# A change to a kernel

A Trainium2 kernel in raw Bass. Each change is traced through the code before it is run; then its result is given, and at the end why.

## The inputs

From the reference program:

~~~python
kernel_name = 'mk_xattn_ffn_d2_seqx_r8_412e62'
~~~

The reference program's inputs, by name, type and shape:

~~~text
x: float32 [8, 128, 256]
ctx_2048: float32 [8, 128, 256]
L0_xattn_encoding: float32 [2, 1, 1, 256, 8]
L0_xattn_Wq: float32 [128, 128]
L0_xattn_bq: float32 [128]
L0_xattn_Wk: float32 [128, 128]
L0_xattn_bk: float32 [128]
L0_xattn_Wv: float32 [128, 128]
L0_xattn_bv: float32 [128]
L0_xattn_Wm: float32 [128, 128]
L0_xattn_bm: float32 [128]
L0_ffn_router_weight: float32 [16, 256]
L0_ffn_e_bias: float32 [16]
L0_ffn_w_up: float32 [16, 256, 128]
L0_ffn_w_down: float32 [16, 128, 256]
L0_ffn_shared_up: float32 [256, 512]
L0_ffn_shared_down: float32 [512, 256]
L1_xattn_Wq: float32 [256, 256]
L1_xattn_Wk: float32 [256, 256]
L1_xattn_Wv: float32 [256, 256]
L1_ffn_W: float32 [256, 256]
L1_ffn_bias: float32 [256]
L1_ffn_rw1: float32 [64, 256]
L1_ffn_rb1: float32 [64]
L1_ffn_rw2: float32 [32, 64]
L1_ffn_rb2: float32 [32]
L1_ffn_A: float32 [16, 16, 256]
L1_ffn_B: float32 [16, 256, 16]
L1_ffn_gates: float32 [16]
~~~

## The kernel

This version passes the check below. Parts that the changes do not touch are left out, as marked.

~~~python
from contextlib import ExitStack
import numpy as np
import concourse.bass as bass
from concourse import mybir
F32 = mybir.dt.float32
BF16 = mybir.dt.bfloat16
I32 = mybir.dt.int32
ALU = mybir.AluOpType
ACT = mybir.ActivationFunctionType
AX_X = mybir.AxisListType.X
P = 128
NB = 8
D = 256
HD = 8
LN_EPS = 1e-5
RMS_EPS = 1e-6
SCALE = HD ** -0.5
TERMS = 6
ROWS = 64
MAX_ROW = 46
TERM_PARTS = ((0, 0, 0, 1, 1, 2), (0, 1, 2, 0, 1, 0))
PAIRS = 8
NE = 16
INTER = 128
SHARED = 512
NCH = NE + SHARED // INTER
TOK = NB * P
HALF = TOK // 2
RH = 64
RSQRT_GUESS = 0x5F3759DF
class Steps:
    def __init__(self, eng, sem):
        self.eng, self.sem, self.base, self.n = eng, sem, 0, 0
    def then(self, ins):
        self.n += 1
        ins.then_inc(self.sem, 1)
        self.eng.wait_ge(self.sem, self.base + self.n)
    def enter(self, i, per):
        self.start, self.per, self.base, self.n = self.base + self.n, per, self.base + self.n + i * per, 0
    def leave(self, times):
        assert self.n == self.per, self.n
        self.base, self.n = self.start + times * self.per, 0
def build(nc, t, out, phases=4):
    with ExitStack() as ctx:
        def sb(name, shape, dt=F32):
            return ctx.enter_context(nc.sbuf_tensor(name, shape, dt))
        def sem(name):
            return ctx.enter_context(nc.semaphore(name))
        psum = ctx.enter_context(nc.psum_tensor("psum", [P, 8, 512], F32))
# ... lines 50 to 55 left out
        eye16 = sb("eye16", [P, P], BF16)
        ctxb = [sb(f"ctx{i}", [P, D]) for i in range(2)]
        xn = [sb(f"xn{i}", [P, D]) for i in range(2)]
        stats = sb("stats", [P, NB, 6])
# ... lines 60 to 115 left out
        scr = nc.dram_tensor("stack_scratch", (2, 2, P * 8, D), BF16, kind="Internal").ap()
        x_in = [sem(f"x_in{i}") for i in range(2)]
        w_in = sem("w_in")
        ctx_in = [sem(f"ctx_in{i}") for i in range(2)]
        xn_ready = sem("xn_ready")
        misc_full = sem("misc_full")
        misc_free = sem("misc_free")
# ... lines 123 to 160 left out
        def misc(u):
            return psum[:, 4 + (u % 3 if u < A_END else u % 2), :]
        def exp_buf(k):
            return psum[:, 2 * (k % 2):2 * (k % 2) + 2, :]
        def pv_bank(i):
            return psum[:, 6 + i, :]
        def a_uses(spot, wm, m, pqk):
            u = [("max", spot // 2, spot % 2)] if m else []
            u += [("maxT", 1)] if spot == 2 else []
            u += [("v+wm",)] if (m or wm) and spot == 4 else []
            u += [("q",)] if pqk and spot == 9 else []
            u += [("maxT", 0)] if m and spot == 10 else []
            u += [("k",)] if pqk and spot == 12 else []
            return u
        def a_index(flags, use):
            return [x for spot in range(2 * PAIRS) for x in a_uses(spot, *flags)].index(use)
        def a_flags(b):
            return b > 0, b < NB - 1, b < NB - 3
        def count(uses, steps, flags, b):
            return sum(len(uses(spot, *flags(b))) for spot in range(2 * steps))
        PROLOGUE = [("cb", 0), ("k", 0), ("q", 0), ("v", 0), ("k", 1), ("q", 1), ("k", 2), ("q", 2)]
        FIRST = 2
        FIRST_MAX = list(range(13)) + [None] + list(range(13, 2 * PAIRS))
        N_PRO = len(PROLOGUE) + len(FIRST_MAX)
        PER_A = count(a_uses, PAIRS, a_flags, 1)
        assert PER_A % 3 == 0 and all(a_flags(b) == a_flags(1) for b in range(1, 5))
        def first_use(start, uses, steps, flags, b):
            if isinstance(b, int):
                return start + sum(count(uses, steps, flags, x) for x in range(b))
            per = count(uses, steps, flags, 1)
            return start + count(uses, steps, flags, 0) - per + per * b
        def a_base(b):
            return first_use(N_PRO, a_uses, PAIRS, a_flags, b)
        A_END = a_base(NB)
        CHUNK = NCH // 4
        FFN_IN = 16 * (2 * 4 + 2)
        B_EARLY = 6
        B_USES = ([("xT", b) for b in range(B_EARLY)] + [("wm",), ("lgT", 0)]
                  + [("xT", b) for b in range(B_EARLY, NB)] + [("lgT", 1), ("lg",)])
        BLOCKS = list(range(NE, NCH)) + list(range(NE))
        N_SHARED = NCH - NE
        GROUPS = 1 + NE
        B_END = A_END + len(B_USES)
        C_PRO = [("xT", 0), ("cT", 0), ("qk", 0), ("v", 0), ("qkT", 0), ("xT", 1), ("cT", 1), ("qk", 1), ("xT", 2),
                 ("qkT", 1), ("cT", 2), ("qk", 2)]
        C_AFTER = 4
        C_STEPS = 4
        AHEAD = {"v": 1, "o": -1, "xT": 3, "cT": 3, "qk": 3, "qkT": 2}
        D_EARLY = {(5, 6): ("dxT", 0), (5, 7): ("dxT", 1), (6, 1): ("dxT", 2), (6, 2): ("dxT", 3),
                   (6, 6): ("dh", 0), (7, 3): ("dlg", 0)}
        def c_uses(spot, o, m, t, pqk, late):
            u = [("v",)] if m and spot == 0 else []
            u += [("qkT",)] if t and spot == 3 else []
            u += [("o",)] if o and spot == 4 else []
            u += [("xT",)] if pqk and spot == 5 else []
            u += [("cT",)] if pqk and spot == 5 else []
            u += [("qk",)] if pqk and spot == 7 else []
            u += [D_EARLY[late, spot]] if (late, spot) in D_EARLY else []
            return u
        def c_flags(b):
            return b > 0, b < NB - 1, b < NB - 2, b < NB - 3, b * (b > 4)
        def c_index(flags, use):
            return [x for spot in range(2 * C_STEPS) for x in c_uses(spot, *flags)].index(use)
        PER_C = count(c_uses, C_STEPS, c_flags, 1)
        C_FIRST = B_END + len(C_PRO)
        def c_base(b):
            return first_use(C_FIRST, c_uses, C_STEPS, c_flags, b)
        C_END = c_base(NB)
        D_USES = [("o",), ("dxT", 4), ("dxT", 5), ("dxT", 6), ("dxT", 7), ("dh", 1), ("dlg", 1)]
        def d_index(use):
            return C_END + D_USES.index(use)
        def y_banks(y):
            return psum[:, 2:4, :] if y % 2 == 0 else psum[:, 6:8, :]
        def add_factors(eng):
            eng.tensor_tensor(qk[:], rope_ab[:, 0], rope_ab[:, 1], ALU.add).then_inc(qk_ready, 1)
        def take_rest(eng, par):
            eng.tensor_tensor(qk_rest[:], qk[:], parts[par][:, :, 0, :], ALU.subtract).then_inc(rest_done, 1)
        def take_third(eng, par):
            eng.tensor_tensor(parts[par][:, :, 2, :], qk_rest[:], parts[par][:, :, 1, :], ALU.subtract
                              ).then_inc(lo_done, 1)
        block = ctx.enter_context(nc.Block())
        @block.sync
        def _(sp):
            def by_channel(par, ten, first, n):
                return scr[par, ten].rearrange("(c t) n -> c t n", t=8)[:, first:first + n, :]
            x_rows = t["x"].rearrange("b p d -> p b d")
            sp.dma_start(xall[:, 0:FIRST, :], x_rows[:, 0:FIRST, :]).then_inc(x_in[0], 16)
            sp.dma_start(ctxb[0][:], t["ctx"][0]).then_inc(ctx_in[0], 16)
            sp.dma_start(wa[:], t["wa"].rearrange("p (w c) -> p w c", w=6)).then_inc(w_in, 16)
            sp.dma_start(cols[:], t["cols"]).then_inc(w_in, 16)
# ... lines 251 to 253 left out
            sp.dma_start(xall[:, FIRST:NB, :], x_rows[:, FIRST:NB, :]).then_inc(x_in[1], 16)
            sp.dma_start(ctxb[1][:], t["ctx"][1]).then_inc(ctx_in[1], 16)
            sp.wait_ge(fill_set, 1)
            for ten in range(2):
                for par in range(2):
                    sp.dma_start(by_channel(par, ten, TERMS, 2), fill[:, ten]).then_inc(fill_out, 16)
            def parts_to_dram(b0, i):
                par, nth = b0 % 2, b0 // 2 + i
                sp.wait_ge(lo_done, b0 + 2 * i + 1)
                if b0 >= 2:
                    for half in range(2):
                        sp.wait_ge(stack_in[par][half], nth * 48)
                src = parts[par]
                for part, (first, n) in enumerate(((0, 3), (3, 2), (5, 1))):
                    sp.dma_start(by_channel(par, 0, first, n), src[:, 0, part:part + 1, :].broadcast_to((P, n, D))
                                 ).then_inc(parts_out[par], 16)
                for first, n in ((0, 3), (3, 2), (5, 1)):
                    sp.dma_start(by_channel(par, 1, first, n), src[:, 1, 0:n, :]).then_inc(parts_out[par], 16)
            def stack_from_dram(b0, i, half):
                par, nth = b0 % 2, b0 // 2 + i
                sp.wait_ge(parts_out[par], nth * 96 + 96)
                src = [scr[par, ten].rearrange("(k r) n -> r k n", r=P)[:, 4 * half:4 * half + 4, :] for ten in range(2)]
                sp.dma_start(qstk[par][:, 4 * half:4 * half + 4, :], src[0]).then_inc(stack_in[par][half], 16)
                for s in range(2):
                    rows = slice(ROWS * s, ROWS * s + ROWS)
                    sp.dma_start(kstk[par][rows, s, 4 * half:4 * half + 4, :], src[1][rows]
                                 ).then_inc(stack_in[par][half], 16)
            def max_rows(ready, par, half):
                sp.wait_ge(misc_free, ready)
                sp.dma_start(qstk[par][MAX_ROW:MAX_ROW + 41:8, 4 * half:4 * half + 4, :],
                             mT[:, half, :]).then_inc(mrow_in[half], 16)
            def inner_weights(first):
                e = bass.ds(first, CHUNK)
                sp.dma_start(wup[:, :, e, :], t["wup"][:, :, e, :]).then_inc(ffn_in, 16)
                sp.dma_start(wdn[:, e, :], t["wdn"][:, e, :]).then_inc(ffn_in, 16)
            sp.wait_ge(fill_out, 64)
            sp.wait_ge(init, 2)
            sp.wait_ge(misc_free, PROLOGUE.index(("v", 0)) + 1)
            sp.dma_start(ctxb[0][:], t["ctx"][2]).then_inc(ctx_in[0], 16)
            for b in range(2):
                parts_to_dram(b, 0)
                for half in range(2):
                    stack_from_dram(b, 0, half)
            max_rows(len(PROLOGUE) + FIRST_MAX.index(None) + 1, 0, 0)
            def slot(b0, i, shape):
                b = b0 + 2 * i
                wm, m, pqk = flags = a_flags(shape)
                max_rows(a_base(b) + a_index(flags, ("maxT", 1)) + 1, b0 % 2, 1)
                if pqk:
                    sp.wait_ge(misc_free, a_base(b) + a_index(flags, ("v+wm",)) + 1)
                    sp.dma_start(ctxb[(b0 + 1) % 2][:], t["ctx"][b + 3]).then_inc(ctx_in[(b0 + 1) % 2], 16)
                if shape < NB - 2:
                    parts_to_dram(b0 + 2, i)
                    sp.wait_ge(st_full, b * PAIRS + 4)
                    stack_from_dram(b0 + 2, i, 0)
                if m:
                    max_rows(a_base(b) + a_index(flags, ("maxT", 0)) + 1, (b0 + 1) % 2, 0)
                if shape == 1:
                    inner_weights(CHUNK * (b - 1))
                if shape < NB - 2:
                    sp.wait_ge(st_full, b * PAIRS + 8)
                    stack_from_dram(b0 + 2, i, 1)
            slot(0, 0, 0)
            with sp.Fori(0, 2) as i:
                for b0 in (1, 2):
                    slot(b0, i, 1)
            slot(5, 0, 5)
            for dst, name in ((wr, "wr"), (rows, "rows")):
                sp.dma_start(dst[:], t[name]).then_inc(ffn_in, 16)
            slot(6, 0, 6)
            slot(7, 0, 7)
            for dst, name in ((wc[:], "wc"), (wd[:], "wd"), (wb[:], "wb"), (w1[:], "w1"), (w2[:], "w2"),
                              (nrb1[:, 0:1], "rb1")):
                sp.dma_start(dst, t[name]).then_inc(w2_in, 16)
            if phases <= 2:
                sp.wait_ge(misc_free, A_END)
                if phases == 2:
                    sp.wait_ge(y_free, 2 * GROUPS)
                sp.dma_start(out.rearrange("b p d -> p b d"), xall[:]).then_inc(out_done, 16)
                sp.wait_ge(out_done, 16)
                return
            for b in range(2):
                sp.wait_ge(misc_free, a_base(5 + b) + a_index(a_flags(5 + b), ("v+wm",)) + 1)
                sp.dma_start(ctxb[b][:], t["ctx"][b]).then_inc(ctx_in[b], 16)
            sp.wait_ge(misc_free, B_END + C_PRO.index(("cT", 0)) + 1)
            sp.dma_start(ctxb[0][:], t["ctx"][2]).then_inc(ctx_in[0], 16)
            for b in range(2):
                parts_to_dram(NB + b, 0)
                for half in range(2):
                    stack_from_dram(NB + b, 0, half)
            def slot_c(b0, i, shape):
                b = b0 + 2 * i
                o, m, t2, pqk, late = c_flags(shape)
                if pqk:
                    sp.wait_ge(misc_free, B_END + C_PRO.index(("cT", 1)) + 1 if shape == 0 else c_base(b))
                    sp.dma_start(ctxb[(b0 + 1) % 2][:], t["ctx"][b + 3]).then_inc(ctx_in[(b0 + 1) % 2], 16)
                if t2:
                    parts_to_dram(NB + b0 + 2, i)
                    sp.wait_ge(st_full, NB * PAIRS + b * C_STEPS + 4)
                    for half in range(2):
                        stack_from_dram(NB + b0 + 2, i, half)
            slot_c(0, 0, 0)
            with sp.Fori(0, 2) as i:
                for b0 in (1, 2):
                    slot_c(b0, i, 1)
            slot_c(5, 0, 5)
            if phases == 3:
                sp.wait_ge(misc_free, C_END)
                sp.dma_start(out.rearrange("b p d -> p b d"), xall[:]).then_inc(out_done, 16)
                sp.wait_ge(out_done, 16)
                return
            for b in range(NB):
                sp.wait_ge(result, b + 1)
                sp.dma_start(out[b], xall[:, b, :]).then_inc(out_done, 16)
            sp.wait_ge(out_done, 16 * NB)
        @block.tensor
        def _(pe):
            def project(par, w, bank):
                src = xn[par] if w == 0 else ctxb[par]
                for r in range(2):
                    last = nc.tensor.matmul(bank[:, r * D:(r + 1) * D], wa[:, w + r, :], src[:],
                                            start=True, stop=True)
                last.then_inc(misc_full, 1)
            def values(par, bank):
                for mb in range(2):
                    last = nc.tensor.matmul(bank[:, mb * P:(mb + 1) * P], ctxb[par][:, mb * P:(mb + 1) * P],
                                            wa[:, 4, :], start=True, stop=True)
                return last
            def max_scores(par, pair, s, bank):
                for nb in range(2):
                    last = nc.tensor.matmul(bank[:, nb * D:(nb + 1) * D],
                                            qstk[par][:, pair, nb * P:(nb + 1) * P], kstk[par][:, s, pair, :],
                                            start=True, stop=True)
                last.then_inc(misc_full, 1)
            def max_transpose(half, bank):
                o = bank.bitcast(BF16)
                for nb in range(2):
                    last = nc.tensor.transpose(o[0:24, nb * P:(nb + 1) * P],
                                               mpart[:, half, nb, :], eye16[:])
                last.then_inc(misc_full, 1)
            def scores(b, par, k, first=False):
                if not first:
                    pe.wait_ge(exp_done, b * PAIRS + k)
                if k % 4 == 0:
                    pe.wait_ge(mrow_in[k // 4], 16 * (b + 1))
                for s in range(2):
                    for mb in range(2):
                        last = nc.tensor.matmul(exp_buf(k)[:, s, mb * D:(mb + 1) * D],
                                                kstk[par][:, s, k, mb * P:(mb + 1) * P], qstk[par][:, k, :],
                                                start=True, stop=True)
                last.then_inc(st_full, 1)
            def pv(b, par, k):
                pe.wait_ge(exp_done, b * PAIRS + k + 2)
                if k % 4 == 0:
                    pe.wait_ge(pv_free, 2 * b + 2 + k // 4)
                for s in range(2):
                    j, g = 2 * (k % 2) + s, k // 2
                    for mb in range(2):
                        last = nc.tensor.matmul(
                            pv_bank(1)[32 * j:32 * j + 32, (g % 2) * D:(g % 2 + 1) * D],
                            vt[par][:, mb, 2 * k + s, :],
                            prob[k % 2][:, (2 * s + mb) * D:(2 * s + mb + 1) * D],
                            start=(mb == 0), stop=(mb == 1))
                last.then_inc(pv_done, 1)
            def output(bank):
                return nc.tensor.matmul(bank, wa[:, 5, :], o3[:], start=True, stop=True)
            pe.wait_ge(w_in, 16 * 6)
            nc.tensor.matmul(misc(0)[:, 0:1], wa[:, 5, :], cols[:, 4:5], start=True, stop=True).then_inc(misc_full, 1)
            for u, (kind, b) in list(enumerate(PROLOGUE))[1:]:
                if u > 2:
                    pe.wait_ge(misc_free, u - 2)
                if kind == "q":
                    pe.wait_ge(xn_ready, b + 1)
                    project(b % 2, 0, misc(u))
                elif kind == "k":
                    pe.wait_ge(ctx_in[b % 2], 16 + 16 * (b // 2))
                    project(b % 2, 2, misc(u))
                else:
                    values(0, misc(u)).then_inc(misc_full, 1)
            u = len(PROLOGUE)
            pe.wait_ge(init, 2)
# ... lines 435 to 445 left out
            def slot(b0, i, shape):
                b = b0 + 2 * i
                wm, m, pqk = flags = a_flags(shape)
                par, other = b0 % 2, (b0 + 1) % 2
                n = 0
                for spot in range(2 * PAIRS):
# ... lines 452 to 458 left out
                    for use in a_uses(spot, *flags):
# ... lines 460 to 468 left out
                        elif use[0] == "k":
                            pe.wait_ge(ctx_in[other], 16 * ((b0 + 3) // 2 + i + 1))
                            project(other, 2, bank)
                        elif use[0] == "maxT":
# ... lines 473 to 490 left out
            def transposes(blocks, bank):
                for n, blk in enumerate(blocks):
                    last = nc.tensor.transpose(bank[:, n * P:(n + 1) * P], blk, eye[:])
                last.then_inc(misc_full, 1)
            def up(c, g):
                n = c * NCH + g
                if n >= 2:
                    pe.wait_ge(relu_done, n - 1)
                elif n == 0:
                    pe.wait_ge(misc_free, A_END + 4)
                for f in range(2):
                    last = nc.tensor.matmul(psum[:, n % 2, :], wup[:, f, BLOCKS[g], :],
                                            xnT[:, f, c * HALF:(c + 1) * HALF], start=(f == 0), stop=(f == 1))
                last.then_inc(h_full, 1)
# ... lines 505 to 576 left out
            def c_use(kind, b, par, bank, u):
                if kind == "xT":
                    pe.wait_ge(xn_ready, 2 * NB + b + 1)
                    transposes([xn[par][:, f * P:(f + 1) * P] for f in range(2)], bank)
                elif kind == "cT":
                    transposes([ctxb[par][:, f * P:(f + 1) * P] for f in range(2)], bank)
                elif kind == "qk":
                    pe.wait_ge(misc_free, u)
                    for ten, src in enumerate((xT1, ctxT[par])):
                        for f in range(2):
                            last = nc.tensor.matmul(bank[:, ten * D:(ten + 1) * D], src[:, f, :],
                                                    wc[:, f, ten * D:(ten + 1) * D], start=(f == 0), stop=(f == 1))
                    last.then_inc(misc_full, 1)
                elif kind == "qkT":
                    transposes([qkn[:, ten, f * P:(f + 1) * P] for ten in range(2) for f in range(2)], bank)
                elif kind == "v":
                    for f in range(2):
                        last = nc.tensor.matmul(bank[:, 0:D], ctxT[par][:, f, :], wc[:, f, 2 * D:3 * D],
                                                start=(f == 0), stop=(f == 1))
                    last.then_inc(misc_full, 1)
                else:
                    pe.wait_ge(o3_ready, NB + b + 1)
                    transposes([o3[:, f * P:(f + 1) * P] for f in range(2)], bank)
# ... lines 600 to 626 left out
            for g in range(NCH):
# ... lines 628 to 630 left out
                n = g - C_AFTER
                if 0 <= n < len(C_PRO):
                    kind, b = C_PRO[n]
                    u = B_END + n
                    pe.wait_ge(misc_free, u - 1)
                    if kind == "cT":
                        pe.wait_ge(ctx_in[b % 2], 16 * (5 + b // 2))
                    c_use(kind, b, b % 2, misc(u), u)
            for half in range(2):
# ... lines 640 to 643 left out
            def slot_c(b0, i, shape):
                b = b0 + 2 * i
                o, m, t2, pqk, late = flags = c_flags(shape)
                n = 0
                for spot in range(2 * C_STEPS):
                    step = spot // 2
                    if spot % 2:
                        pv_c(b, b0 % 2, step)
                    elif step < C_STEPS - 1:
                        scores_c(b, b0 % 2, step + 1)
                    elif m:
                        for half in range(2):
                            pe.wait_ge(stack_in[(b0 + 1) % 2][half], 48 * ((b0 + 1) // 2 + i + 5))
                        scores_c(b + 1, (b0 + 1) % 2, 0)
                    for kind, *what in c_uses(spot, *flags):
                        u = c_base(b) + n
                        if kind in ("dxT", "dh", "dlg"):
                            pe.wait_ge(misc_free, u - 1 if kind == "dxT" else u)
                            d_use(kind, what[0], misc(u))
                            n += 1
                            continue
                        pe.wait_ge(misc_free, u - 1)
                        if kind == "cT":
                            pe.wait_ge(ctx_in[(b0 + 1) % 2], 16 * ((b0 + 3) // 2 + i + 5))
                        c_use(kind, b + AHEAD[kind], (b0 + AHEAD[kind]) % 2, misc(c_base(b0) + n), u)
                        n += 1
            slot_c(0, 0, 0)
# ... lines 671 to 675 left out
            def ring(use):
                u = d_index(use)
                if use[0] == "o":
                    pe.wait_ge(misc_free, u - 1)
                    c_use("o", NB - 1, 1, misc(u), u)
                else:
                    pe.wait_ge(misc_free, u - 1 if use[0] == "dxT" else u)
                    d_use(*use, misc(u))
            def wide(b):
                if b >= 4:
                    pe.wait_ge(result, b - 3)
                for f in range(2):
                    last = nc.tensor.matmul(psum[:, b % 4, :], xnT[:, f, b * P:(b + 1) * P], wd[:, f, :],
                                            start=(f == 0), stop=(f == 1))
                last.then_inc(wide_done, 1)
            def flip_wxa(b):
                if b >= 2:
                    pe.wait_ge(wt_done, b - 1)
                pe.wait_ge(wxa_done, b + 1)
                for f in range(2):
                    last = nc.tensor.transpose(psum[:, 6 + b % 2, f * P:(f + 1) * P], wxa[b % 4][:, f * P:(f + 1) * P],
                                               eye[:])
                last.then_inc(wt_full, 1)
            def delta(b):
                pe.wait_ge(wt_done, b + 1)
                for f in range(2):
                    last = nc.tensor.matmul(psum[:, b % 4, 0:D], wxaT[b % 2][:, f, :], wb[:, f, :],
                                            start=False, stop=(f == 1), skip_group_check=True)
                last.then_inc(delta_done, 1)
# ... lines 705 to 735 left out
        @block.scalar
        def _(act):
            def exps(b, k):
                act.wait_ge(st_full, b * PAIRS + k + 1)
                nc.scalar.activation(prob[k % 2][:], exp_buf(k).rearrange("p a n -> p (a n)"), ACT.Exp,
                                     scale=SCALE).then_inc(exp_done, 1)
            def first_parts(b, par, gone):
                act.wait_ge(qk_ready, b + 2)
                if gone is not None:
                    act.wait_ge(parts_out[par], gone * 96)
                nc.scalar.copy(parts[par][:, :, 0, :], qk[:]).then_inc(hi_done, 1)
            def second_parts(b, par):
                act.wait_ge(rest_done, b + 1)
                nc.scalar.copy(parts[par][:, :, 1, :], qk_rest[:]).then_inc(mid_done, 1)
            act.dma_start(eye[:], t["eye"]).then_inc(w_in, 16)
            act.drain().then_inc(exp_done, 1)
            for b in range(2):
                first_parts(b, b, None)
                second_parts(b, b)
            def slot(b0, i, shape):
                b = b0 + 2 * i
                for k in range(PAIRS):
                    exps(b, k)
                    if shape < NB - 2 and k == 0:
                        first_parts(b + 2, b0 % 2, (b0 + 2) // 2 + i)
                    if shape < NB - 2 and k == 2:
                        second_parts(b + 2, b0 % 2)
            slot(0, 0, 0)
            with act.Fori(0, 2) as i:
                for b0 in (1, 2):
                    slot(b0, i, 1)
            for b in (5, 6, 7):
                slot(b, 0, b)
            if phases < 2:
                return
            def activate(c, g):
                n = c * NCH + g
                act.wait_ge(h_full, n + 1)
                nc.scalar.activation(rel[n % 2][:], psum[:, n % 2, :], ACT.Relu).then_inc(relu_done, 1)
                act.wait_ge(relu_done, n + 1)
                nc.scalar.activation(act2[n % 2][:], rel[n % 2][:], ACT.Square).then_inc(a_done, 1)
            for g in range(3):
                activate(0, g)
            u = A_END + B_USES.index(("lg",))
            act.wait_ge(misc_full, u + 1)
            nc.scalar.activation(sc[:].rearrange("p b e -> p (b e)"), misc(u)[:, 0:NB * NE],
                                 ACT.Exp, scale=-1.0).then_inc(sig_ready, 1)
            for g in range(3, NCH):
                activate(0, g)
            if phases < 3:
                for g in range(NCH):
                    activate(1, g)
                return
            def squares(b, u, bank):
                act.wait_ge(misc_full, u + 1)
                nc.scalar.activation(sq[:], bank, ACT.Square).then_inc(sq_done, 1)
            def first_parts_c(u, bank, par, gone):
                act.wait_ge(misc_full, u + 1)
                act.wait_ge(parts_out[par], gone * 96)
                nc.scalar.copy(parts[par][:, :, 0, :], bank.rearrange("p (t n) -> p t n", t=2)).then_inc(hi_done, 1)
            def second_parts_c(u, par):
                act.wait_ge(misc_free, u + 1)
                nc.scalar.copy(parts[par][:, :, 1, :], qk_rest[:]).then_inc(mid_done, 1)
            for g in range(NCH):
                activate(1, g)
                n = g - 1 - C_AFTER
                if 0 <= n < len(C_PRO) and C_PRO[n][0] in ("qk", "qkT"):
                    kind, b = C_PRO[n]
                    u = B_END + n
                    if kind == "qk":
                        squares(b, u, misc(u))
                    else:
                        first_parts_c(u, misc(u), b % 2, 4)
                if 0 < n <= len(C_PRO) and C_PRO[n - 1][0] == "qkT":
                    second_parts_c(B_END + n - 1, C_PRO[n - 1][1] % 2)
            def silu_exp(c, u):
                act.wait_ge(misc_full, u + 1)
                nc.scalar.activation(eh[:], misc(u)[:, 0:D], ACT.Exp, bias=nrb1[:, 1:2], scale=-1.0
                                     ).then_inc(eh_done, 1)
            def gap_exp(c):
                act.wait_ge(gap_done, c + 1)
                nc.scalar.activation(top_i[:, 0:4], top_i[:, 0:4], ACT.Exp).then_inc(egap_done, 1)
            def slot_c(b0, i, shape):
                b = b0 + 2 * i
                o, m, t2, pqk, late = flags = c_flags(shape)
                for k in range(C_STEPS):
                    act.wait_ge(st_full, NB * PAIRS + b * C_STEPS + k + 1)
                    nc.scalar.activation(prob[k % 2][:], exp_buf(k).rearrange("p a n -> p (a n)"), ACT.Exp,
                                         scale=SCALE).then_inc(exp_done, 1)
                    if shape == 7 and k == 0:
                        silu_exp(0, c_base(6) + c_index(c_flags(6), ("dh", 0)))
                    if shape == 7 and k == 3:
                        gap_exp(0)
                    if t2 and k == 0 and shape:
                        squares(b + 2, c_base(b) - 1, misc(c_base(b0) - 1))
                    if t2 and k == 2:
                        n = c_index(flags, ("qkT",))
                        first_parts_c(c_base(b) + n, misc(c_base(b0) + n), b0 % 2, (b0 + 2) // 2 + i + 4)
                    if t2 and k == 3:
                        second_parts_c(c_base(b) + c_index(flags, ("qkT",)), b0 % 2)
            slot_c(0, 0, 0)
            with act.Fori(0, 2) as i:
                for b0 in (1, 2):
                    slot_c(b0, i, 1)
            for b in (5, 6, 7):
                slot_c(b, 0, b)
            if phases < 4:
                return
            def take_wxa(b):
                act.wait_ge(wt_full, b + 1)
                if b >= 2:
                    act.wait_ge(delta_done, b - 1)
                nc.scalar.copy(wxaT[b % 2][:], psum[:, 6 + b % 2, 0:D].rearrange("p (f n) -> p f n", f=2)
                               ).then_inc(wt_done, 1)
            for b in range(3):
                take_wxa(b)
            silu_exp(1, d_index(("dh", 1)))
            take_wxa(3)
            gap_exp(1)
            for b in range(4, NB):
                take_wxa(b)
        @block.gpsimd
        def _(pool):
            steps = Steps(pool, pool_step)
            for i in range(2):
                nc.gpsimd.memset(kstk[i][:].bitcast(F32), 0.0).then_inc(init, 1)
            def rotate(ready):
                pool.wait_ge(misc_free, ready)
                add_factors(nc.gpsimd)
            def rest(b, par):
                pool.wait_ge(hi_done, b + 1)
                take_rest(nc.gpsimd, par)
            def third(b, par):
                pool.wait_ge(mid_done, b + 1)
                take_third(nc.gpsimd, par)
            def negate(ready, half):
                pool.wait_ge(misc_free, ready)
                part = [mpart[:, half].rearrange("n b (s q p) -> n b s q p", s=2, q=3)[:, :, :, q, :] for q in range(3)]
                m, x, zero = (v.rearrange("n b (s p) -> n b s p", s=2) for v in (mneg[:, half], mx[:, half], zeros[:]))
                steps.then(nc.gpsimd.tensor_tensor(m, zero, x, ALU.subtract))
                for q in range(2):
                    steps.then(nc.gpsimd.tensor_tensor(part[q], m, zero, ALU.add))
                    steps.then(nc.gpsimd.tensor_tensor(m, m, part[q], ALU.subtract))
                nc.gpsimd.tensor_tensor(part[2], m, zero, ALU.add).then_inc(neg_done, 1)
            nc.gpsimd.memset(zeros[:], 0.0).then_inc(init, 1)
            pool.wait_ge(init, 3)
            nc.gpsimd.drain().then_inc(qk_ready, 1)
            for b in range(1, 3):
                rotate(PROLOGUE.index(("q", b)) + 1)
                if b < 2:
                    rest(b, b)
                    third(b, b)
            for half in range(2):
                negate(len(PROLOGUE) + FIRST_MAX.index(PAIRS * (half + 1) - 1) + 1, half)
            def slot(b0, i, shape):
                b = b0 + 2 * i
                wm, m, pqk = flags = a_flags(shape)
                if shape < NB - 2:
                    rest(b + 2, b0 % 2)
                    third(b + 2, b0 % 2)
                if m:
                    negate(a_base(b) + a_index(flags, ("max", 3, 1)) + 1, 0)
                if pqk:
                    rotate(a_base(b) + a_index(flags, ("k",)) + 1)
                if m:
                    negate(a_base(b) + a_index(flags, ("max", 7, 1)) + 1, 1)
            slot(0, 0, 0)
            with pool.Fori(0, 2) as i:
                steps.enter(i, 2 * 2 * 5)
                for b0 in (1, 2):
                    slot(b0, i, 1)
# ... lines 907 to 915 left out
        def _(dve):
# ... lines 917 to 930 left out
            def rows_of(b):
                return xall[:, b, :] if isinstance(b, int) else xall[:, bass.ds(b, 1), :].rearrange("p o n -> p (o n)")
            def norm_stats(first, n):
                for b in range(first, first + n):
                    last = nc.vector.bn_stats(stats[:, b, :], xall[:, b, :])
                steps.then(last)
                for b in range(first, first + n):
                    last = nc.vector.bn_aggr(mv[:, b, :], stats[:, b, :])
                steps.then(last)
                rsqrt(rstd[:, first:first + n], mv[:, first:first + n, 1], 1.0, LN_EPS, n)
            def normalize(b, par):
                nc.vector.tensor_scalar(xn[par][:], xall[:, b, :], mv[:, b, 0:1], rstd[:, b:b + 1] if isinstance(b, int)
                                        else rstd[:, bass.ds(b, 1)], ALU.subtract, ALU.mult).then_inc(xn_ready, 1)
            def factors(ten, bank):
                for r in range(2):
                    last = nc.vector.scalar_tensor_tensor(
                        out=rope_ab[:, r, ten, :], in0=bank[:, r * D:(r + 1) * D],
                        scalar=cols[:, 2 * ten + r:2 * ten + r + 1], in1=rope[:, r, :], op0=ALU.add, op1=ALU.mult)
                last.then_inc(misc_free, 1)
            def take_values(par, bank):
                return nc.vector.tensor_copy(vt[par][:, :, :, 0:HD],
                                             bank[:, 0:D].rearrange("m (a h d) -> m a h d", a=2, d=HD))
            def row_max(pair, s, bank):
                half, p4 = pair // 4, pair % 4
                nc.vector.tensor_reduce(mx[:, half, :, 4 * s + p4:4 * s + p4 + 1],
                                        bank.rearrange("n (b m) -> n b m", b=2), AX_X, ALU.max).then_inc(misc_free, 1)
            def take_maxT(half, bank):
                nc.vector.tensor_copy(mT[:, half, :], bank.bitcast(BF16)[0:24, 0:D]).then_inc(misc_free, 1)
            def add_output(b, bank):
                xb = rows_of(b)
                return nc.vector.scalar_tensor_tensor(out=xb, in0=bank[:, D:2 * D], scalar=cb[:], in1=xb,
                                                      op0=ALU.add, op1=ALU.add)
            def flip(b, i):
                dve.wait_ge(pv_done, b * PAIRS + 4 * (i + 1))
                nc.vector.transpose(pvT[i][:], pv_bank(1)).then_inc(pv_free, 1)
            def divide(b, i):
                dve.wait_ge(pv_free, 2 * b + i + 3)
                cells = pvT[i][:].rearrange("p (x r) -> p x r", r=32)
                steps.then(nc.vector.reciprocal(den[i][:], cells[:, :, HD]))
                o = o2[:].rearrange("p (n g d) -> p g n d", g=4, d=HD)
                for g in range(2):
                    last = nc.vector.tensor_tensor(
                        o[:, 2 * i + g], cells[:, 8 * g:8 * g + 8, 0:HD],
                        den[i][:, 8 * g:8 * g + 8].unsqueeze(2).broadcast_to((P, 8, HD)), ALU.mult)
                steps.then(last)
                if i == 1:
                    nc.vector.transpose(o3[:], o2[:]).then_inc(o3_ready, 1)
# ... lines 978 to 1018 left out
            def slot(b0, i, shape):
                b = b0 + 2 * i
                wm, m, pqk = flags = a_flags(shape)
                if pqk:
                    normalize(b + 3, (b0 + 1) % 2)
                n = 0
# ... lines 1025 to 1071 left out
            def spread(small, big, n):
                return small.unsqueeze(2).broadcast_to((P, big, n))
            def pick(hot_o, peak, v, groups, n):
                num = rows[:, 3 * NE:3 * NE + n] if n == NE else rows[:, 4 * NE - n:4 * NE]
                num = num.unsqueeze(1).broadcast_to((P, groups, n))
                th = hot_t[:].rearrange("p b e -> p (b e)")[:, 0:groups * n].rearrange("p (b e) -> p b e", e=n)
                low = top_i[:, 0:groups]
                steps.then(nc.vector.tensor_reduce(peak.unsqueeze(2), v, AX_X, ALU.max))
                steps.then(nc.vector.tensor_tensor(th, v, spread(peak, groups, n), ALU.is_equal))
                steps.then(nc.vector.tensor_tensor(th, th, num, ALU.mult))
                steps.then(nc.vector.tensor_reduce(low.unsqueeze(2), th, AX_X, ALU.min))
                steps.then(nc.vector.tensor_tensor(hot_o, num, spread(low, groups, n), ALU.is_equal))
            def drop(v, hot_i):
                steps.then(nc.vector.scalar_tensor_tensor(out=v, in0=hot_i, scalar=-3.0e38, in1=v,
                                                          op0=ALU.mult, op1=ALU.add))
# ... lines 1087 to 1137 left out
            steps.then(nc.vector.tensor_scalar(nrb1[:, 1:2], nrb1[:, 0:1], -1.0, None, ALU.mult))
            dve.wait_ge(misc_free, B_END)
            def add_group(c, g):
                if g < N_SHARED - 1:
# ... lines 1142 to 1167 left out
            def c_use(kind, par, bank, b):
                if kind == "xT":
                    nc.vector.tensor_copy(xT1[:], bank[:, 0:D].rearrange("p (f n) -> p f n", f=2)
                                          ).then_inc(misc_free, 1)
                elif kind == "cT":
                    nc.vector.tensor_copy(ctxT[par][:], bank[:, 0:D].rearrange("p (f n) -> p f n", f=2)
                                          ).then_inc(misc_free, 1)
                elif kind == "qk":
                    dve.wait_ge(sq_done, b + 1)
                    steps.then(nc.vector.tensor_reduce(
                        ss[:].unsqueeze(2), sq[:].rearrange("n (h d) -> n h d", d=HD), AX_X, ALU.add))
                    rsqrt(rs[:], ss[:], 1.0 / HD, RMS_EPS, 64)
                    for ten in range(2):
                        last = nc.vector.tensor_tensor(
                            qkn[:, ten].rearrange("n (h d) -> n h d", d=HD),
                            bank[:, ten * D:(ten + 1) * D].rearrange("n (h d) -> n h d", d=HD),
                            rs[:, 32 * ten:32 * ten + 32].unsqueeze(2).broadcast_to((P, 32, HD)), ALU.mult)
                    last.then_inc(misc_free, 1)
                elif kind == "qkT":
                    dve.wait_ge(hi_done, NB + b + 1)
                    dve.wait_ge(lo_done, NB + b)
                    nc.vector.tensor_tensor(qk_rest[:], bank.rearrange("p (t n) -> p t n", t=2),
                                            parts[par][:, :, 0, :], ALU.subtract).then_inc(misc_free, 1)
                elif kind == "v":
                    nc.vector.tensor_copy(vt[par][:].rearrange("m a h r -> m (a h) r")[:, :, 0:HD],
                                          bank[:, 0:D].rearrange("m (h d) -> m h d", d=HD)).then_inc(misc_free, 1)
                else:
                    nc.vector.tensor_tensor(rows_of(b), bank[:, 0:D], rows_of(b), ALU.add).then_inc(misc_free, 1)
            def divide_c(b, i):
                dve.wait_ge(pv_done, NB * PAIRS + b * C_STEPS + 2 * (i + 1))
                nc.vector.transpose(pvT[i][:], pv_bank(i)).then_inc(pv_free, 1)
                dve.wait_ge(pv_free, 2 * NB + 2 * b + i + 3)
                cells = pvT[i][:].rearrange("p (x r) -> p x r", r=32)
                steps.then(nc.vector.reciprocal(den[i][:], cells[:, :, HD]))
                steps.then(nc.vector.tensor_tensor(
                    o2[:, i * P:(i + 1) * P].rearrange("p (n g d) -> p g n d", n=4, d=HD),
                    cells[:, :, 0:HD].rearrange("p (g n) d -> p g n d", g=4),
                    den[i][:].rearrange("p (g n) -> p g n", g=4).unsqueeze(3).broadcast_to((P, 4, 4, HD)), ALU.mult))
                if i == 1:
                    nc.vector.transpose(o3[:], o2[:]).then_inc(o3_ready, 1)
            for g in range(NCH):
                add_group(1, g)
                n = g - C_AFTER
                if 0 <= n < len(C_PRO):
                    kind, b = C_PRO[n]
                    dve.wait_ge(misc_full, B_END + n + 1)
                    c_use(kind, b % 2, misc(B_END + n), b)
                    if kind == "xT" and b == 0:
                        normalize(2, 0)
            dve.wait_ge(y_free, 2 * GROUPS)
            norm_stats(4, 4)
            def d_use(kind, n, bank):
                if kind == "dxT":
                    nc.vector.tensor_copy(xnT[:, :, n * P:(n + 1) * P],
                                          bank[:, 0:D].rearrange("p (f n) -> p f n", f=2)).then_inc(misc_free, 1)
                    if n % 4 < 2:
                        normalize(n + 2, n % 2)
                elif kind == "dh":
                    dve.wait_ge(eh_done, n + 1)
                    nc.vector.tensor_scalar(zh[:], bank[:, 0:D], nrb1[:, 0:1], None, ALU.add)
                    steps.then(nc.vector.tensor_scalar(eh[:], eh[:], 1.0, None, ALU.add))
                    steps.then(nc.vector.reciprocal(eh[:], eh[:]))
                    nc.vector.tensor_tensor(eh[:], eh[:], zh[:], ALU.mult).then_inc(misc_free, 1)
                else:
                    lg = sel_s[:, 0:4, :]
                    h0, h1 = hot[0][:, 0:4, :], hot[1][:, 0:4, :]
                    for q in range(2):
                        row = rows[:, (q + 1) * NE:(q + 2) * NE].unsqueeze(1).broadcast_to((P, 4, NE))
                        src = bank[:, 0:4 * NE].rearrange("p (b e) -> p b e", e=NE) if q == 0 else lg
                        steps.then(nc.vector.tensor_tensor(lg, src, row, ALU.add))
                    pick(h0, top[0][:, 0:4], lg, 4, NE)
                    drop(lg, h0)
                    pick(h1, top[1][:, 0:4], lg, 4, NE)
                    nc.vector.tensor_tensor(top_i[:, 0:4], top[1][:, 0:4], top[0][:, 0:4], ALU.subtract
                                            ).then_inc(gap_done, 1)
                    if n == 0:
                        nc.vector.drain().then_inc(misc_free, 1)
                    else:
                        weights_of(1)
            def weights_of(c):
                h0, h1 = hot[0][:, 0:4, :], hot[1][:, 0:4, :]
                dve.wait_ge(egap_done, c + 1)
                steps.then(nc.vector.tensor_scalar(top[0][:, 0:4], top_i[:, 0:4], 1.0, None, ALU.add))
                steps.then(nc.vector.reciprocal(top[0][:, 0:4], top[0][:, 0:4]))
                steps.then(nc.vector.tensor_tensor(top[1][:, 0:4], top_i[:, 0:4], top[0][:, 0:4], ALU.mult))
                steps.then(nc.vector.tensor_tensor(h0, h0, spread(top[0][:, 0:4], 4, NE), ALU.mult))
                steps.then(nc.vector.tensor_tensor(h1, h1, spread(top[1][:, 0:4], 4, NE), ALU.mult))
                ins = nc.vector.tensor_tensor(comb[:, 4 * c:4 * c + 4, :], h0, h1, ALU.add)
                if c:
                    ins.then_inc(misc_free, 1)
                    dve.wait_ge(misc_free, d_index(("dlg", 1)) + 1)
                else:
                    steps.then(ins)
            def slot_c(b0, i, shape):
                b = b0 + 2 * i
                o, m, t2, pqk, late = flags = c_flags(shape)
                if pqk:
                    normalize(b + 3, (b0 + 1) % 2)
                n = 0
                for spot in range(2 * C_STEPS):
                    if spot == 7:
                        divide_c(b, 1)
                    for kind, *what in c_uses(spot, *flags):
                        dve.wait_ge(misc_full, c_base(b) + n + 1)
                        if what:
                            d_use(kind, what[0], misc(c_base(b) + n))
                            n += 1
                            continue
                        if kind == "v" and shape:
                            dve.wait_ge(pv_done, NB * PAIRS + b * C_STEPS)
                        c_use(kind, (b0 + AHEAD[kind]) % 2, misc(c_base(b0) + n), b + AHEAD[kind])
                        n += 1
                    if spot == 5:
                        divide_c(b, 0)
                    if spot == 4 and shape == 5:
                        norm_stats(0, 4)
                        for early in range(2):
                            normalize(early, early)
                    if spot == 5 and shape == 7:
                        weights_of(0)
            slot_c(0, 0, 0)
            with dve.Fori(0, 2) as i:
                steps.enter(i, 2 * (1 + 12 + 4))
                for b0 in (1, 2):
                    slot_c(b0, i, 1)
            steps.leave(2)
            for b in (5, 6, 7):
                slot_c(b, 0, b)
            def ring(use):
                u = d_index(use)
                dve.wait_ge(misc_full, u + 1)
                if use[0] == "o":
                    c_use("o", 1, misc(u), NB - 1)
                else:
                    d_use(*use, misc(u))
            def weigh(b):
                dve.wait_ge(wide_done, b + 1)
                if b >= 4:
                    dve.wait_ge(wt_full, b - 3)
                nc.vector.tensor_tensor(wxa[b % 4][:].rearrange("p (e r) -> p e r", e=NE),
                                        psum[:, b % 4, D:2 * D].rearrange("p (e r) -> p e r", e=NE),
                                        spread(comb[:, b, :], NE, D // NE), ALU.mult).then_inc(wxa_done, 1)
            def add_bias(b):
                steps.then(nc.vector.tensor_tensor(xall[:, b, :], xall[:, b, :], rows[:, 4 * NE:4 * NE + D], ALU.add))
            def finish(b):
                dve.wait_ge(delta_done, b + 1)
                nc.vector.tensor_tensor(xall[:, b, :], psum[:, b % 4, 0:D], xall[:, b, :], ALU.add
                                        ).then_inc(result, 1)
            weigh(0)
            ring(("o",))
            dve.wait_ge(misc_free, d_index(("o",)) + 1)
            norm_stats(4, 4)
            normalize(4, 0)
            normalize(5, 1)
            weigh(1)
            ring(("dxT", 4))
            ring(("dxT", 5))
            weigh(2)
            ring(("dxT", 6))
            weigh(3)
            ring(("dxT", 7))
            for b in range(4):
                add_bias(b)
            finish(0)
            finish(1)
            ring(("dh", 1))
            finish(2)
            finish(3)
            for b in range(4, NB):
                add_bias(b)
            ring(("dlg", 1))
            for b in range(4, NB):
                weigh(b)
            for b in range(4, NB):
                finish(b)
def layouts(inp):
    a = {k: np.asarray(v) for k, v in inp.items()}
    half, p4, s, d = np.meshgrid(np.arange(2), np.arange(4), np.arange(2), np.arange(HD), indexing="ij")
    c0 = (16 * d + 8 * half + 4 * s + p4).ravel()
    c0_rot = (16 * (d ^ 1) + 8 * half + 4 * s + p4).ravel()
    dd = d.ravel()
    k_, s_, d_ = np.meshgrid(np.arange(PAIRS), np.arange(2), np.arange(HD), indexing="ij")
    v0 = (16 * d_ + 8 * (k_ // 4) + 4 * s_ + k_ % 4).ravel()
    j_, g_, e_ = np.meshgrid(np.arange(4), np.arange(4), np.arange(HD), indexing="ij")
    kk = 2 * g_ + j_ // 2
    o0 = (16 * e_ + 8 * (kk // 4) + 4 * (j_ % 2) + kk % 4).ravel()
    wq, wk, wv, wm = (a[f"L0_xattn_W{x}"] for x in "qkvm")
    bq, bk, bv, bm = (a[f"L0_xattn_b{x}"] for x in "qkvm")
    wa = np.concatenate([wq[c0].T, wq[c0_rot].T, wk[c0].T, wk[c0_rot].T, wv[v0].T, wm[:, o0].T], axis=1)
    sign = np.where(dd % 2, 1.0, -1.0).astype(np.float32)
    one = (((np.arange(P) % 16) >= 5) & ((np.arange(P) % 16) < 11)).astype(np.float32)
    cols = np.stack([bq[c0], bq[c0_rot], bk[c0], bk[c0_rot], bv[o0], bm, sign, one], axis=1)
    enc = a["L0_xattn_encoding"].reshape(2, D, HD)
    rope = np.concatenate([enc[0].T[dd], enc[1].T[dd]], axis=1)
    bf16 = mybir.dt.np(BF16)
    def blocks(w):
        return w.reshape(2, P, -1).transpose(1, 0, 2)
    up = a["L0_ffn_w_up"].reshape(NE, 2, P, INTER).transpose(2, 1, 0, 3)
    s_up = a["L0_ffn_shared_up"].reshape(2, P, NCH - NE, INTER).transpose(1, 0, 2, 3)
# ... lines 1367 to 1383 left out
    t = {"wr": blocks(a["L0_ffn_router_weight"].T), "rows": np.broadcast_to(row, (P, row.size)),
         "wup": np.concatenate([up, s_up], axis=2), "wdn": np.concatenate([dn, s_dn], axis=1),
         "wc": wc, "wd": blocks(np.concatenate([a["L1_ffn_W"].T, wA], axis=1)), "wb": blocks(wB),
         "w1": blocks(a["L1_ffn_rw1"].T), "w2": rw2, "rb1": np.tile(a["L1_ffn_rb1"], 2).reshape(2 * RH, 1),
         "x": a["x"], "ctx": a["ctx_2048"], "wa": wa, "cols": cols, "rope": rope,
         "eye": np.eye(P, dtype=np.float32), "eye16": np.eye(P).astype(bf16)}
    return {k: np.ascontiguousarray(v) for k, v in t.items()}
def kernel(**inputs):
    import concourse.bacc as bacc
    from concourse.bass_utils import run_bass_kernel_spmd
    nc = bacc.Bacc("TRN2", target_bir_lowering=False, num_devices=1)
    arrays = {f"in_{k}": v for k, v in layouts(inputs).items()}
    t = {k[3:]: nc.dram_tensor(k, v.shape, mybir.dt.from_np(v.dtype), kind="ExternalInput").ap()
         for k, v in arrays.items()}
    out = nc.dram_tensor("out_0", (NB, P, D), F32, kind="ExternalOutput").ap()
    build(nc, t, out)
    return run_bass_kernel_spmd(nc, [arrays], core_ids=[0]).results[0]["out_0"]
~~~

## The check

Each version is built for the chip and then run in the instruction-level simulator with its race detector on. The run must end, and the outputs must be finite and agree with the reference within bounds. A version can fail by a data race, a semaphore race, a deadlock, NaN or inf, wrong values, a read of memory that it has not written, or a refusal by the build. The simulator fills memory that was never written with NaN and refuses most reads of bytes that still belong to an earlier tile.

## Change 1, to the kernel above

~~~diff
--- before.py
+++ after.py
@@ -344,9 +344,6 @@
             def slot_c(b0, i, shape):
                 b = b0 + 2 * i
                 o, m, t2, pqk, late = c_flags(shape)
-                if pqk:
-                    sp.wait_ge(misc_free, B_END + C_PRO.index(("cT", 1)) + 1 if shape == 0 else c_base(b))
-                    sp.dma_start(ctxb[(b0 + 1) % 2][:], t["ctx"][b + 3]).then_inc(ctx_in[(b0 + 1) % 2], 16)
                 if t2:
                     parts_to_dram(NB + b0 + 2, i)
                     sp.wait_ge(st_full, NB * PAIRS + b * C_STEPS + 4)
@@ -818,6 +815,9 @@
             def slot_c(b0, i, shape):
                 b = b0 + 2 * i
                 o, m, t2, pqk, late = flags = c_flags(shape)
+                if pqk:
+                    act.wait_ge(misc_free, B_END + C_PRO.index(("cT", 1)) + 1 if shape == 0 else c_base(b))
+                    act.dma_start(ctxb[(b0 + 1) % 2][:], t["ctx"][b + 3]).then_inc(ctx_in[(b0 + 1) % 2], 16)
                 for k in range(C_STEPS):
                     act.wait_ge(st_full, NB * PAIRS + b * C_STEPS + k + 1)
                     nc.scalar.activation(prob[k % 2][:], exp_buf(k).rearrange("p a n -> p (a n)"), ACT.Exp,
@@ -1265,8 +1265,8 @@
                     normalize(b + 3, (b0 + 1) % 2)
                 n = 0
                 for spot in range(2 * C_STEPS):
-                    if spot == 7:
-                        divide_c(b, 1)
+                    if spot in (3, 7):
+                        divide_c(b, spot // 7)
                     for kind, *what in c_uses(spot, *flags):
                         dve.wait_ge(misc_full, c_base(b) + n + 1)
                         if what:
@@ -1277,8 +1277,6 @@
                             dve.wait_ge(pv_done, NB * PAIRS + b * C_STEPS)
                         c_use(kind, (b0 + AHEAD[kind]) % 2, misc(c_base(b0) + n), b + AHEAD[kind])
                         n += 1
-                    if spot == 5:
-                        divide_c(b, 0)
                     if spot == 4 and shape == 5:
                         norm_stats(0, 4)
                         for early in range(2):
~~~

### Trace

1. Hunks in order.
 - Hunk 1, sync queue, `slot_c`: the `misc_free` wait and the load of `ctxb[(b0 + 1) % 2]` (+16 on `ctx_in`) are removed.
 - Hunk 2, scalar queue, `slot_c`: the same wait and load are put before the `for k in range(C_STEPS)` loop.
 - Hunk 3, vector queue: `divide_c(b, 0)` now comes at the start of spot 3 (pv bank 0, `pvT[0]`, `den[0]`, first half of `o2`, `pv_free`).
 - Hunk 4, vector queue: the old call after spot 5 is removed.

2. Does the sync queue lose an ordering with hunk 1? The rest of its `slot_c` has its own waits: `lo_done` and `stack_in` in `parts_to_dram`, then `st_full`, and `parts_out` in `stack_from_dram`. None relied on the removed wait for the stack buffers. That closes on those lines.

3. Is the load legal on the new queue, and is slot 0 ordered? The Trainium skill's DMA page makes both SP and ACT hardware-DGE issuers, so it is legal. In slot 0 the wait is `B_END + C_PRO.index(("cT", 1)) + 1` = B_END+7. The vector engine's copy of cT 1 follows the PE transpose that read `ctxb[1]`, so block 3 overwrites bytes already consumed. The earlier `ctx_in[1]` increments were awaited by that PE use. Slot 0's load closes.

4. Numbers for the ring. `C_PRO` has 12 entries, so C_FIRST = B_END+12. Slot 0 flags are o=False, m=t2=pqk=True, giving v, qkT, xT, cT, qk: five uses, u = B_END+12 to B_END+16. Hence c_base(1) = B_END+17. The qk use of slot 0, at spot 7, is u = B_END+16 and concerns block 0+3 = 3. In slots 1 to 4, six uses per slot: c_base(2) = B_END+23.

5. What does the scalar wait in slot 1 require? `act.wait_ge(misc_free, ... else c_base(b))` with b=1 needs B_END+17. Uses are freed in ring order, one increment each (`dve.wait_ge(misc_free, B_END)` precedes phase C, and `second_parts_c` waits u+1 for use u). B_END+17 therefore includes the increment of the qk use at u = B_END+16.

6. What does that qk use require on the vector engine? In `c_use`, kind "qk" begins with `dve.wait_ge(sq_done, b + 1)`, with b = 0 + AHEAD["qk"] = 3, so sq_done >= 4. Its `misc_free` increment is on the last `qkn` multiply, after this wait.

7. Who supplies the fourth sq_done? `squares` is called for the `C_PRO` qk entries, blocks 0, 1 and 2: three increments. In scalar `slot_c` the call is `if t2 and k == 0 and shape: squares(b + 2, c_base(b) - 1, ...)`. With shape 0 it is skipped. The next is slot 1, k=0: squares(3, B_END+16, ...), the fourth increment. No other printed line increments `sq_done`.

8. Where does this call stand against the new wait? In slot 1 the scalar queue must first pass `misc_free >= B_END+17`, then issue the DMA, then the k=0 exponential, then `squares`. The vector engine cannot make B_END+17 before that `squares`. Scalar waits for vector, vector waits for scalar. On the sync queue the same wait blocked neither, since scalar work ran on. The cycle does not depend on timing.

9. Could an earlier fault stop the run? Slot 0's moved divide waits pv_done >= NB*PAIRS+2, supplied by PE's `pv_c(b, b0 % 2, step)` at spots 1 and 3. PE issues the spot-3 one before qkT, so the vector engine is not waiting on a use that follows it. `pv_c` and `scores_c` bodies are left out, so their inner waits are not settled here.

10. Does the early write to `o2` hit the previous `transpose(o3[:], o2[:])`? In later slots `divide_c(b, 0)` first waits on `pv_free` from its own new transpose and on the reciprocal through `steps`. Both are younger vector instructions than the o3 transpose, and the queue is strict FIFO, with each op starting after the earlier pipeline has drained. The write to `o2` cannot overtake the read.

11. Step counts: each loop slot still makes 1+12+4 steps, so `steps.enter(i, 2 * (1 + 12 + 4))` holds. In slot 5 `norm_stats` now runs after divide 0; they touch different buffers. The order i=0 then i=1 on `pv_free` is kept.

12. Weighing: the moved divide shows no fault in the printed lines. The moved load creates a certain wait cycle at the first loop trip, slot 1: `misc_free` B_END+17 against `sq_done` 4. No schedule avoids it, and nothing certain precedes it. The forecast is a hang.

Verdict before the run: it deadlocks (chance of passing: 2 in 100).

### Result

The version deadlocked.

~~~text
DeadlockException: Deadlock detected!
simulate(): machine quiescent with 18 timeline(s) still parked — deadlock:
  core 0 I-3660: parked on SemWait { wait: SyncWait { sync_type: semaphore, id: 115, ant_name: Some("mid_done"), wait_mode: sem_ge_reg, wait_value: None, wait_reg: Some("Pool_tmp_3657") }, receive_overhead_ns: 35 }
  core 0 I-4967: parked on SemWait { wait: SyncWait { sync_type: semaphore, id: 139, ant_name: Some("sq_done"), wait_mode: sem_ge_imm, wait_value: Some(4), wait_reg: None }, receive_overhead_ns: 7 }
  core 0 I-5646: parked on SemWait { wait: SyncWait { sync_type: semaphore, id: 116, ant_name: Some("lo_done"), wait_mode: sem_ge_reg, wait_value: None, wait_reg: Some("SP_tmp_380") }, receive_overhead_ns: 0 }
[cut]
~~~

## Trying a fix

Step 8 found it: I-4967, parked on `sq_done` 4, is the vector wait that step 6 traces, while scalar waits for `misc_free` B_END+17. The `mid_done` and `lo_done` waits follow downstream. The load must stay on the scalar queue, but behind `squares`.

~~~diff
--- before.py
+++ after.py
@@ -816,7 +816,4 @@
                 b = b0 + 2 * i
                 o, m, t2, pqk, late = flags = c_flags(shape)
-                if pqk:
-                    act.wait_ge(misc_free, B_END + C_PRO.index(("cT", 1)) + 1 if shape == 0 else c_base(b))
-                    act.dma_start(ctxb[(b0 + 1) % 2][:], t["ctx"][b + 3]).then_inc(ctx_in[(b0 + 1) % 2], 16)
                 for k in range(C_STEPS):
                     act.wait_ge(st_full, NB * PAIRS + b * C_STEPS + k + 1)
@@ -829,4 +826,7 @@
                     if t2 and k == 0 and shape:
                         squares(b + 2, c_base(b) - 1, misc(c_base(b0) - 1))
+                    if pqk and k == 0:
+                        act.wait_ge(misc_free, B_END + C_PRO.index(("cT", 1)) + 1 if shape == 0 else c_base(b))
+                        act.dma_start(ctxb[(b0 + 1) % 2][:], t["ctx"][b + 3]).then_inc(ctx_in[(b0 + 1) % 2], 16)
                     if t2 and k == 2:
                         n = c_index(flags, ("qkT",))
~~~

`squares` now supplies the fourth `sq_done` before the scalar queue waits for B_END+17, so the vector engine can free that use; later loop slots repeat this order. PE needs the loaded block only at spot 5, and the exponentials needed for the previous slot are already issued. The load keeps its buffer wait. The remaining risk is the moved divide, whose PE waits are partly left out, and its early write to `o2`; both look ordered, so a pass is likely. Chance of passing: 88 in 100.

The patched version passed the check.

The run confirms that scalar gets past slot 1 once `squares` comes first; the patched version was not run on a chip. It cures the cycle, giving up only the load's place before the k=0 exponential, in slot 0 too. "must stay ... behind `squares`" is too strong: slot 1's buffer needs only B_END+11, so a lower wait would do. The messages shown hold only the vector half of the cycle; that scalar waits for `misc_free` is read from the code. "follow downstream" is inferred for both `mid_done` and `lo_done`: Pool's phase C lines are left out.

## Why change 1 failed

The rule comes from the code: a queue cannot pass a wait whose increment depends on its own later instruction. Before the change the same wait stood on the sync queue, which does not issue `squares`, so the scalar queue ran on and supplied what the vector engine needed. The printed waits would hang a chip too; not run there.

The trace in hindsight. The forecast was right, and steps 5 to 8 decided it. One step is false in its reasoning: step 10 says "each op starting after the earlier pipeline has drained". The Trainium skill's VectorE page says a next op that is not held starts earlier. The conclusion there has other support: the `o2` write follows the waits on the new transpose's `pv_free` and on the reciprocal through `steps`.

Step 9 rested partly on the left-out `pv_c` and `scores_c`, and step 11's twelve steps on the left-out `rsqrt`. The patched version keeps the moved `divide_c(b, 0)`, which settles those doubts for the simulator only. The trace named no second fault, and the run showed none.

To carry over. When a wait and its DMA move to another engine's queue, list what that queue issues after the wait and follow the awaited increment back. If it needs one of those later instructions, as `misc_free` at `c_base(b)` needed `squares`, the queues deadlock.
